# A change to a kernel

A Trainium2 kernel in raw Bass. Each change is traced through the code before it is run; then its result is given, and at the end why.

## The inputs

From the reference program:

~~~python
kernel_name = 'mk_decoder_postln_d2_seqx_r8_8a3c34'
~~~

The reference program's inputs, by name, type and shape:

~~~text
x: float32 [16, 128, 128]
ctx_2048: float32 [16, 128, 256]
mask_BxS2_fk1: float32 [16, 128]
L0_attn_norm_w: float32 [4, 128]
L0_attn_norm_b: float32 [4, 128]
L0_attn_in_proj_w: float32 [4, 512, 128]
L0_attn_conv_w: float32 [4, 256, 4]
L0_attn_conv_b: float32 [4, 256]
L0_attn_x_proj_w: float32 [4, 40, 256]
L0_attn_dt_proj_w: float32 [4, 256, 8]
L0_attn_dt_proj_b: float32 [4, 256]
L0_attn_A_log: float32 [4, 256, 16]
L0_attn_D: float32 [4, 256]
L0_attn_out_proj_w: float32 [4, 128, 256]
L0_attn_normf_w: float32 [128]
L0_attn_normf_b: float32 [128]
L0_xattn_W_src: float32 [256, 256]
L0_xattn_b_src: float32 [256]
L0_xattn_W_tgt: float32 [128, 128]
L0_xattn_b_tgt: float32 [128]
L0_xattn_W_out: float32 [128, 256]
L0_xattn_b_out: float32 [128]
L0_ffn_wqkv: float32 [2, 128, 1536]
L0_ffn_q_scale: float32 [2, 64]
L0_ffn_k_scale: float32 [2, 64]
L0_ffn_wo: float32 [2, 512, 128]
L0_ffn_ln_g: float32 [2, 128]
L0_ffn_ln_b: float32 [2, 128]
L0_ffn_w1: float32 [2, 128, 682]
L0_ffn_b1: float32 [2, 682]
L0_ffn_w2: float32 [2, 341, 128]
L0_ffn_b2: float32 [2, 128]
L1_attn_w_attn: float32 [384, 128]
L1_attn_b_attn: float32 [384]
L1_attn_w_proj: float32 [128, 128]
L1_attn_b_proj: float32 [128]
L1_xattn_Wq: float32 [128, 1024]
L1_xattn_Wkv: float32 [256, 2048]
L1_xattn_null_kv: float32 [2, 64]
L1_xattn_Wout: float32 [1024, 128]
L1_xattn_ln_scale: float32 [128]
L1_xattn_ln_bias: float32 [128]
L1_ffn_ln_g: float32 [128]
L1_ffn_ln_b: float32 [128]
L1_ffn_w1: float32 [512, 128]
L1_ffn_w2: float32 [128, 512]
~~~

## The kernel

This version passes the check below. Parts that the changes do not touch are left out, as marked.

~~~python
from contextlib import ExitStack
import numpy as np
import concourse.bass as bass
from concourse import mybir
ALU = mybir.AluOpType
ACT = mybir.ActivationFunctionType
F32 = mybir.dt.float32
BF16 = mybir.dt.bfloat16
U16 = mybir.dt.uint16
U32 = mybir.dt.uint32
AX = mybir.AxisListType
P = 128
NB = 16
T = 128
C = 128
BANK = 512
QB = 4
QT = QB * T
# ... lines 19 to 21 left out
MD = 256
MC = MD // P
DS = 16
DR = 8
XPM = 2 * DS + DR
M_IN = 0
M_XP = M_IN + 2 * MD
M_DT = M_XP + MC * XPM
M_CB = M_DT + MD
M_DB = M_CB + MC
M_NW = M_DB + MC
M_NB = M_NW + 1
# ... lines 34 to 39 left out
def quadratic():
    quad = 1.0 / 3 - 3.0 / 8 * TINY
    root = quad ** 0.5
    shift = (-0.5 + 9.0 / 64 * TINY ** 2) / (2 * root)
    return root, shift, 1.0 - TINY ** 3 / 128 - shift ** 2
# ... lines 45 to 48 left out
    def sb(self, name, shape, dt=F32):
        return self.ctx.enter_context(self.nc.sbuf_tensor(f"{self.tag}_{name}", shape, dt))
# ... lines 51 to 67 left out
def ln_stats(dve, chain, tiles, stats, mv, mv_ready):
    for j, t in enumerate(tiles):
        last = dve.bn_stats(stats[:, j, :], t)
    chain.link(last)
    for j in range(len(tiles)):
        last = dve.bn_aggr(mv[:, j, :], stats[:, j, :])
    last.then_inc(mv_ready, 1)
# ... lines 75 to 79 left out
def ln_apply(dve, srcs, outs, mv, rstd):
    for j, (s, o) in enumerate(zip(srcs, outs)):
        last = dve.tensor_scalar(o, s, mv[:, j, 0:1], rstd[:, j:j + 1], ALU.subtract, ALU.mult)
    return last
class Weights:
    def __init__(self, nc, ctx, tag, w_dram, rows_dram=None):
        self.tag, self.w_dram, self.rows_dram = tag, w_dram, rows_dram
        self.W = ctx.enter_context(nc.sbuf_tensor(tag + "_W", [P, w_dram.shape[1]], F32))
# ... lines 88 to 96 left out
def load_constants(nc, k, x, cst):
    with ExitStack() as ctx:
# ... lines 99 to 101 left out
        with nc.Block() as block:
            @block.sync
            def _(sp):
                sp.dma_start(k["X"][:, :, :], x).then_inc(loaded, 16)
                sp.dma_start(k["ident"][:, :], cst["mats"][:, 0:P]).then_inc(loaded, 16)
# ... lines 107 to 109 left out
            def _(dve):
                dve.memset(k["neghalf"][:, :], -0.5).then_inc(cast, 1)
                dve.memset(k["vertex"][:, :], quadratic()[1]).then_inc(cast, 1)
                dve.memset(k["tiny"][:, :], TINY).then_inc(cast, 1)
                dve.wait_ge(loaded, 64)
                dve.tensor_copy(k["identb"][:, :], k["ident"][:, :]).then_inc(cast, 1)
# ... lines 116 to 118 left out
def mamba_phase(nc, k, w_dram, taps_dram, next_weights):
    R, ident, neghalf = k["R"], k["ident"], k["neghalf"]
    NQ = NB // QB
    NK = MC * DS
    LAG = 3
    PROJECT_AT = LAG + 8
    OUT_AT = LAG + 10
    SLOTS = 4
    STEPS = 2 * MC
    NC = DS // 2
    H_SLOTS = 6
    rows_dram = nc.dram_tensor("m_rows_dram", [2, 2 * DS, QT], F32)
    with ExitStack() as ctx:
# ... lines 132 to 135 left out
        hT = s.sb("hT", [P, QB, T + 3])
        taps = s.sb("taps", [P, MC, 4, P])
        convw = s.sb("convw", [P, MC, 4, P])
        v = s.sb("v", [XPM, QT])
        ab = s.sb("ab", [P, MC, QT])
        rl = s.sb("rl", [P, MC, QT])
        se = s.sb("se", [P, MC, QT])
        small = s.sb("small", [P, MC, QT])
        center = s.sb("center", [P, QB])
        zs = s.sb("zs", [P, 3, MC, QT])
        u = s.sb("u", [P, 3, MC, QT])
        dt = s.sb("dt", [P, 2, MC, QT])
        dtu1 = s.sb("dtu1", [P, 2, QT])
        dBu1 = s.sb("dBu1", [P, 4, QT])
# ... lines 150 to 155 stand in the diff
        stats = s.sb("stats", [P, QB, 6])
        mv = s.sb("mv", [P, QB, 2])
        rstd = s.sb("rstd", [P, QB])
        ps = s.banks()
# ... lines 160 to 170 stand in the diff
        cols = lambda lay, a, n: Wp[:, lay, a:a + n]
        inw = [cols(lay, M_IN, 2 * MD) for lay in range(2)]
        xpw = [cols(lay, M_XP, MC * XPM).rearrange("p (k c) -> p k c", k=MC) for lay in range(2)]
        dtw = [cols(lay, M_DT, MD) for lay in range(2)]
        al = [cols(lay, M_AL, MC * DS).rearrange("p (k c) -> p k c", k=MC) for lay in range(2)]
        outw = Ws[:, M_OUT - M_WP:M_OUT - M_WP + MC * C].rearrange("p (k c) -> p k c", k=MC)
        tokens = lambda t: t.rearrange("p (b t) -> p b t", b=QB)
# ... lines 178 to 191 stand in the diff
            eng.wait_ge(q["a_done"], n)
            return ring_bank(n)
        held = [None]
        layer_slot = lambda j: (j + 1) // NQ % 2
        def ahead_tensor(pe, ar, w, i, j, to, three):
            if w == "turn":
                pe.wait_ge(q["xn_ready"], j + 1)
                bank = ar.fill(pe)
                for b in range(QB):
# ... lines 201 to 207 stand in the diff
                if tap == 0:
                    held[0] = ar.fill(pe)
# ... lines 210 to 249 stand in the diff
                act.activation(se[:, i, :], ab[:, i, :], ACT.Exp, scale=-1.0).then_inc(q["se_ready"], 1)
# ... lines 251 to 258 stand in the diff
                if j >= 1:
                    act.wait_ge(q["dA0_ready"], DS * j)
                    act.wait_ge(q["dA1_ready"], DS * j)
                act.activation(dt[:, to, i, :], se[:, i, :], ACT.Ln, bias=1.0).then_inc(q["log_ready"], 1)
            elif w == "apply":
                act.wait_ge(q["center_ready"], j + 1)
                for b in range(QB):
                    ins = act.activation(xn[:, b, :], R[:, quad * QB + b, :], ACT.Identity, bias=center[:, b:b + 1], scale=rstd[:, b:b + 1])
                ins.then_inc(q["xn_ready"], 1)
        def ahead_pool(pool, w, i, j, to, three):
            if w == "convw":
                pool.wait_ge(q["w_loaded"], 32 * max((j + 1) // NQ, 1))
                by_tap = inw[layer_slot(j)][:, 0:MD].rearrange("p (c e) -> p c e", c=MC).unsqueeze(2)
                pool.tensor_tensor(convw[:, :, :, :], taps[:, :, :, :], bc(by_tap, [P, MC, 4, P]), ALU.mult).then_inc(q["convw_ready"], 1)
            elif w == "rstd":
# ... lines 274 to 280 stand in the diff
            if w == "stats":
                ln_stats(dve, ch, tiles, stats, mv, q["mv_ready"])
            elif w == "center":
                dve.wait_ge(q["rstd_ready"], j + 1)
                dve.wait_ge(q["mv_ready"], j + 1)
                for b in range(QB):
                    ins = dve.tensor_scalar(center[:, b:b + 1], mv[:, b, 0:1], rstd[:, b:b + 1], -1.0, ALU.mult, ALU.mult)
# ... lines 288 to 306 stand in the diff
        in_order = [w for turn in sorted(AHEAD) for w in AHEAD[turn]]
        def decay(act, layer):
            if layer:
                act.wait_ge(q["w_loaded"], 32 * layer)
            count = max(layer, 1)
            act.activation(A[:, layer % 2, :, :], al[layer % 2], ACT.Exp).then_inc(q["exp_neg"], 1)
            act.wait_ge(q["exp_neg"], count)
            act.mul(A[:, layer % 2, :, :], A[:, layer % 2, :, :], -1.0).then_inc(q["A_ready"], 1)
        def load_ahead(sp, layer):
            sp.dma_start(Wp[:, layer % 2, :], w_dram[bass.ds(layer, 1), :, 0:M_WP].rearrange("l p w -> (l p) w")).then_inc(q["w_loaded"], 16)
            sp.dma_start(taps[:, :, :, :], taps_dram[bass.ds(layer, 1), :, :, :].rearrange("l c k e -> (l c) k e").partition_broadcast(P)).then_inc(q["w_loaded"], 16)
        def load_rows(sp, chunk, half):
            pair = 2 * (chunk % (DS // 2))
            src = rows_dram[half, :, :].rearrange("(k n) t -> k n t", k=2)[:, pair:pair + 2, :].rearrange("k n t -> k (n t)")
            sp.dma_start(rows[:, chunk % SLOTS, :, :], src.partition_broadcast(P)).then_inc(rows_in[chunk % SLOTS], 16)
        def rows_there(eng, g):
            chunk = g // STEPS
            if chunk >= 2:
# ... lines 325 to 334 stand in the diff
            END = QUADS * NK
            schedule = {}
            for j in range(ahead):
                for turn in sorted(AHEAD):
# ... lines 339 to 347 stand in the diff
                    def load_late(layer):
                        sp.dma_start(Ws[:, :], w_dram[bass.ds(layer, 1), :, M_WP:M_W].rearrange("l p w -> (l p) w")).then_inc(q["ws_loaded"], 16)
                    load_late(0)
                    for chunk in range(2, QUADS * NC):
                        f, m = divmod(chunk, NC)
# ... lines 353 to 359 stand in the diff
                            sp.wait_ge(q["a_used"], projected(f - 1))
                            load_late(layer)
                        if quad == 1 and m == 0 and layer == ML - 1:
                            next_weights.start(sp)
                        if chunk >= SLOTS:
# ... lines 365 to 371 stand in the diff
                    sp.wait_ge(q["ws_loaded"], 16 * ML)
                @block.vector
                def _(dve):
                    ch = Chain(dve, q["dve_step"])
                    def input_term(g):
                        f, i = divmod(g, NK)
                        if i % STEPS == 0:
                            rows_there(dve, g)
                        if i == 0 and f >= 1:
                            dve.wait_ge(q["dtu0_ready"], f)
                        if g >= MC:
                            dve.wait_ge(q["scan_done"], g - MC + 1)
# ... lines 384 to 390 stand in the diff
                    def output(f, c):
                        if f % NQ == 0 and c == 0:
                            dve.wait_ge(q["ws_loaded"], 16 * (f // NQ + 1))
                        dve.wait_ge(q["acc_done"], NK * (f + 1) - MC + c + 1)
                        dve.scalar_tensor_tensor(ps[:, c, :], u[:, f % 3, c, :], Ws[:, M_D - M_WP + c:M_D - M_WP + c + 1], ps[:, c, :], ALU.mult, ALU.add).then_inc(q["skipped"], 1)
                    def gate(f, c):
                        dve.wait_ge(q["skipped"], MC * f + c + 1)
                        dve.tensor_tensor(y[:, c, :], ps[:, c, :], zs[:, f % 3, c, :], ALU.mult).then_inc(q["y_ready"], 1)
                    input_term(0)
                    for g in range(END + OUT_AT + 1):
                        f, i = g // NK - 1, g % NK
                        if f >= 0 and i == LAG + 1:
                            output(f, 0)
                            output(f, 1)
                            gate(f, 0)
                            gate(f, 1)
                        if f >= 0 and i == OUT_AT:
                            dve.wait_ge(q["a_used"], projected(f) - 1)
                            dve.wait_ge(q["a_done"], projected(f))
                            tiles = R[:, f % NQ * QB:(f % NQ + 1) * QB, :]
                            out = ring_bank(projected(f)).rearrange("p (b c) -> p b c", b=QB)
                            dve.tensor_tensor(tiles, out, tiles, ALU.add).then_inc(q["a_used"], 1)
                        if g + 1 < END and (g + 1) % MC == 0:
                            input_term(g + 1)
                        if g < END:
                            scan(g)
                        for w, i, j in prepared(g):
                            if w == "stats" and j >= NQ - 1:
                                dve.wait_ge(q["a_used"], projected(j + 1 - NQ))
                            ahead_vector(dve, ch, w, i, j, (j + 1) % 2, (j + 1) % 3, (j + 1) % NQ)
                @block.gpsimd
# ... lines 422 to 427 stand in the diff
                            pool.wait_ge(q["dtu1_ready"], f)
                        if g // MC >= 4:
                            pool.wait_ge(q["scan_done"], g - 4 * MC + 1)
                        pool.tensor_tensor(term_of(g), dtu1[:, f % 2, :], row_of(g, 0), ALU.mult).then_inc(q["dbu1_done"], 1)
                    for g in range(1, 1 + 2 * MC, MC):
                        input_term(g)
                    for g in range(END):
                        pool.wait_ge(q["scan_done"], g + 1)
                        if g % STEPS == 0:
                            rows_there(pool, g)
                        if g >= 6:
                            pool.wait_ge(q["acc_done"], g - 5)
                        pool.tensor_tensor(hc[:, g % 6, :], h[:, g % H_SLOTS, :], row_of(g, 1), ALU.mult).then_inc(q["hc_done"], 1)
                        if g % MC == 0 and g + 5 < END:
                            input_term(g + 5)
                        for w, i, j in prepared(g):
# ... lines 444 to 446 left out
                def _(act):
                    def decays(g):
                        f, i = divmod(g, NK)
                        if f and i == 0 and f % NQ == 0:
                            act.wait_ge(q["A_ready"], f // NQ)
                        if i < MC and f >= 1:
                            act.wait_ge(q["dt_ready"], MC * (f - 1) + i + 1)
# ... lines 454 to 467 stand in the diff
                            ahead_scalar(act, w, i, j, (j + 1) % 2, (j + 1) % 3, (j + 1) % NQ)
                @block.tensor
                def _(pe):
                    ar = Ring(ps, RING_BANKS, q["a_done"], q["a_used"])
                    def summed(g):
                        f, i = divmod(g, NK)
                        pe.wait_ge(q["hc_done"], g + 1)
                        if f >= 1 and i < MC:
                            pe.wait_ge(q["y_ready"], MC * (f - 1) + i + 1)
                        pe.matmul(ps[:, g % MC, :], ident[:, :], hc[:, g % 6, :], start=(i < MC), stop=(i >= NK - MC)).then_inc(q["acc_done"], 1)
                    def project(f):
                        if f % NQ == 0:
                            pe.wait_ge(q["ws_loaded"], 16 * (f // NQ + 1))
                        pe.wait_ge(q["y_ready"], MC * (f + 1))
                        bank = ar.fill(pe)
                        for b in range(QB):
# ... lines 484 to 492 stand in the diff
                            if w == "in" and j % NQ == NQ - 1 and i == 0:
                                pe.wait_ge(q["w_loaded"], 32 * ((j + 1) // NQ))
                            if w == "conv" and j % NQ == NQ - 1 and i == 0:
                                pe.wait_ge(q["convw_ready"], (j + 1) // NQ)
                            ahead_tensor(pe, ar, w, i, j, (j + 1) % 2, (j + 1) % 3)
            s.barrier()
        with nc.Block(no_gpsimd_drain=True) as block:
            @block.sync
# ... lines 501 to 507 stand in the diff
                    load_rows(sp, chunk, 0)
                for slot in range(2):
                    sp.wait_ge(rows_in[slot], 16)
            @block.vector
# ... lines 512 to 522 stand in the diff
            def _(pool):
                for w, i in in_order:
                    ahead_pool(pool, w, i, 0, 0, 0)
            @block.scalar
            def _(act):
                act.wait_ge(q["w_loaded"], 32)
                decay(act, 0)
                for w, i in in_order:
                    ahead_scalar(act, w, i, 0, 0, 0, 0)
            @block.tensor
            def _(pe):
                ar = Ring(ps, RING_BANKS, q["a_done"], q["a_used"])
                pe.wait_ge(q["w_loaded"], 32)
                for w, i in in_order:
                    if w == "conv" and i == 0:
                        pe.wait_ge(q["convw_ready"], 1)
                    ahead_tensor(pe, ar, w, i, 0, 0, 0)
        s.barrier()
        all_layers()
class Ring:
    def __init__(self, ps, banks, done, used):
        self.ps, self.banks, self.done, self.used, self.n = ps, banks, done, used, 0
    def fill(self, pe):
        if self.n >= len(self.banks):
            pe.wait_ge(self.used, self.n - len(self.banks) + 1)
        self.n += 1
        return self.ps[:, self.banks[(self.n - 1) % len(self.banks)], :]
# ... lines 550 to 557 left out
ATT_SEMS = "scores_done scores_used probs_ready pt_done pt_used pv_done o_used".split()
def att_tensor(pe, q, ps, a, H, dh, G, mask, score_banks=(0, 1, 6), others=None, before_scores=None, before_values=None):
    NS = len(score_banks)
    def scores(h):
        bank = ps[:, score_banks[h % NS], :]
# ... lines 563 to 572 left out
    def transposed(h):
# ... lines 574 to 576 left out
        for b in range(QB):
            ins = pe.transpose(ps[:, PT_BANKS[h % 2], b * T:(b + 1) * T], a["prob"][:, h % NPR, b, 0:T], a["ident"][:, :])
        ins.then_inc(q["pt_done"], 1)
    def weighted(h):
        g, slot = h % G, (h // G) % 2
# ... lines 582 to 586 left out
        bank = ps[:, O_BANKS[slot], 0:QB * G * (dh + 1)].rearrange("p (b g d) -> p b g d", b=QB, g=G)
# ... lines 588 to 602 left out
def att_scalar(act, q, ps, a, H, scale, width, others=None):
    def to_sbuf(h):
# ... lines 605 to 607 left out
        act.copy(a["pT"][:, h % 2, :], ps[:, PT_BANKS[h % 2], :]).then_inc(q["pt_used"], 1)
    for h in range(H):
        act.wait_ge(q["scores_used"], h + 1)
        pr = a["prob"][:, h % NPR, :, 0:width]
        act.activation(pr, pr, ACT.Exp, scale=scale).then_inc(q["probs_ready"], 1)
# ... lines 613 to 617 left out
def att_vector(dve, chain, q, ps, a, H, dh, G, null=None, score_banks=(0, 1, 6), others=None):
    NS = len(score_banks)
    def finish(i):
# ... lines 621 to 624 left out
        if null is not None:
            dve.wait_ge(q["null_out"], i + 1)
            chain.link(dve.tensor_tensor(a["otmp"][:, :, :, :], o, null["part"][:, i % 2, :, :].unsqueeze(2), ALU.add))
# ... lines 628 to 630 left out
        dve.tensor_tensor(out, o[:, :, :, 0:dh], bc(a["rec"][:, :, 0:G].unsqueeze(3), [P, QB, G, dh]), ALU.mult).then_inc(q["o_used"], 1)
    done = 0
    for h in range(H):
# ... lines 634 to 648 left out
        dve.tensor_tensor(a["prob"][:, h % NPR, :, 0:T], s, bc(mx.unsqueeze(2), [P, QB, T]), ALU.subtract).then_inc(q["scores_used"], 1)
# ... lines 650 to 661 left out
def attention_phase(nc, k, d, kind):
    X, ident, neghalf = k["X"], k["ident"], k["neghalf"]
    H, dh, G = dict(cross0=(8, 16, 4), causal=(16, 8, 8), cross1=(16, 64, 1))[kind]
    scale = float(dh) ** -0.5
    HD = H * dh
    NC = HD // P
# ... lines 668 to 673 left out
    with ExitStack() as ctx:
# ... lines 675 to 701 left out
        ps = s.banks()
# ... lines 703 to 711 left out
        if kind == "cross1":
            a_ring = lambda: Ring(ps, (6, 7), q["a_done"], q["a_used"])
            hs = BANK // dh
            def schedule(now, before):
# ... lines 716 to 730 left out
                order = [w for h in range(-1, H + 1) for w in work[h] if w[0] != "y"]
# ... lines 732 to 735 left out
        def load_context(sp, quad):
            sp.dma_start(ctq[:, :, :], d["ctx"][:, :, bass.ds(quad * QT, QT)]).then_inc(q["ctx_loaded"], 16)
            if kind == "cross0":
                sp.dma_start(mrow[:, :], d["mask_r"][bass.ds(quad * QT, QT)].partition_broadcast(P)).then_inc(q["ctx_loaded"], 16)
        with nc.Block(no_gpsimd_drain=True) as block:
# ... lines 741 to 754 left out
            def _(dve):
                dve.memset(a["vo"][:, :, :, dh:dh + 1], 1.0).then_inc(q["init"], 1)
                if kind == "cross1":
                    dve.memset(nv[:, dh:dh + 1], 1.0).then_inc(q["init"], 1)
                    dve.memset(kz4[64:128, :, 0, :], 0.0).then_inc(q["init"], 1)
# ... lines 760 to 762 left out
                    dve.tensor_tensor(by_head(qn[:, :]), by_head(wq), bc(nk[:, :].unsqueeze(1), [P, H, dh]), ALU.mult).then_inc(q["dve_step"], 1)
                    dve.wait_ge(q["dve_step"], 1)
                    dve.tensor_reduce(wqn[:, :], by_head(qn[:, :]), AX.X, ALU.add).then_inc(q["init"], 1)
            @block.gpsimd
            def _(pool):
                if kind == "cross1":
                    pool.memset(kz4[0:64, :, 1, :], 0.0).then_inc(q["init"], 1)
        s.barrier()
        def run(quad, now, before, more=False):
            norms = (2 if kind == "cross1" else 1) if before else 0
            if kind == "cross1":
                order, work, at = schedule(now, before)
                null["at"] = lambda h: at[("n", 0)]
            with nc.Block(no_gpsimd_drain=True) as block:
                ahead = [] if before else d["ahead"]
                if KC == 2 and more or ahead:
                    @block.sync
                    def _(sp):
# ... lines 781 to 789 left out
                        else:
                            sp.wait_ge(q["a_used"], max(n for w, n in at.items() if w[0] in "kv"))
# ... lines 792 to 799 left out
                if kind == "cross1":
                    @block.tensor
                    def _(pe):
                        ar = a_ring()
                        def do(w):
# ... lines 805 to 809 left out
                            if w[0] == "y":
                                if ar.n:
                                    pe.wait_ge(q["a_used"], ar.n)
# ... lines 813 to 834 left out
                            ins.then_inc(q["a_done"], 1)
# ... lines 836 to 851 left out
                    def _(act):
                        ar = a_ring()
# ... lines 854 to 877 left out
                else:
                    @block.tensor
                    def _(pe):
                        ar, dr = a_ring(), d_ring()
                        if before:
                            project_out(pe, dr.fill(pe)).then_inc(q["d_done"], 1)
# ... lines 884 to 889 left out
                        ins.then_inc(q["a_done"], 1)
# ... lines 891 to 899 left out
                        pe.matmul(kring.fill(pe), wq, xT[:, :], start=True, stop=True).then_inc(kring.done, 1)
# ... lines 901 to 905 left out
                        ar.drained(pe)
# ... lines 907 to 918 left out
                        ins.then_inc(q["a_done"], 1)
                    if now:
                        @block.scalar
                        def _(act):
                            ar = a_ring()
                            act.copy(xT[:, :], ar.take(act)).then_inc(q["a_used"], 1)
                            if kind == "causal":
                                act.activation(kT[:, :], ar.take(act), ACT.Identity, bias=bk).then_inc(q["a_used"], 1)
                                act.activation(a["qT"][:, 0, :], ar.take(act), ACT.Identity, bias=bq).then_inc(q["a_used"], 1)
                            att_scalar(act, q, ps, a, H, scale, width)
                            act.copy(a["oT"][:, 0, :], ar.take(act)).then_inc(q["a_used"], 1)
                @block.gpsimd
                def _(pool):
                    def norm(j):
                        ln_rstd(pool, QB, mv, rstd, neghalf, 1e-6 if j + 1 < norms else 1e-5, q["mv_ready"], j + 1, q["pool_step"], j + 1, q["rstd_ready"])
                    if kind == "cross1" and now:
                        for h in range(H):
# ... lines 936 to 938 left out
                            pool.tensor_tensor(null["part"][:, h % 2, :, :], bc(a["prob"][:, h % NPR, :, T:T + 1], [P, QB, dh + 1]),
                                               bc(nv[:, :].unsqueeze(1), [P, QB, dh + 1]), ALU.mult).then_inc(q["null_out"], 1)
# ... lines 941 to 946 left out
                def _(dve):
# ... lines 948 to 950 left out
                    last = quad * QB - QB if now else quad * QB
# ... lines 952 to 997 left out
                    if kind != "cross1":
                        def split(h):
                            dve.tensor_scalar(a["kz"][:, h, :], kT[:, :], head(h), None, ALU.mult).then_inc(q["kz_ready"], 1)
# ... lines 1001 to 1031 left out
def join_phase(nc, k, tag, normf_dram=None):
    X, R, neghalf = k["X"], k["R"], k["neghalf"]
    NQ = NB // QB
    own = normf_dram is not None
    first = NQ if own else 0
    with ExitStack() as ctx:
# ... lines 1038 to 1046 left out
        order = ([("S", 0), ("S", 1), ("A", 0), ("S", 2), ("A", 1), ("S", 3), ("A", 2), ("J", 0), ("A", 3)] if own else [("J", 0)])
# ... lines 1048 to 1091 left out
FL, FH, FD, FHID, FHC = 2, 8, 64, 341, 3
# ... lines 1093 to 1098 left out
def local_phase(nc, k, w_dram, rows_dram, rot_dram):
    X, R, ident, neghalf, shift = k["X"], k["R"], k["ident"], k["neghalf"], k["shift"]
    H, dh, HD = FH, FD, FH * FD
    NC = HD // P
    with ExitStack() as ctx:
        s = Scope(nc, ctx, "f")
        W = s.sb("W", [P, F_W])
# ... lines 1106 to 1115 left out
        hT = s.sb("hT", [P, QT])
# ... lines 1117 to 1128 left out
        ps = s.banks()
# ... lines 1130 to 1145 left out
                dve.tensor_copy(R[:, :, :], X[:, :, :]).then_inc(q["init"], 1)
# ... lines 1147 to 1163 left out
        def vector_order(steps):
            order, held = [], []
# ... lines 1166 to 1174 left out
        def run(quad, now, before):
# ... lines 1176 to 1178 left out
            last = quad * QB - QB if now else quad * QB
            kz4 = a["kz"][:, :, :].rearrange("p (c e) t -> p c e t", e=2)
            with nc.Block(no_gpsimd_drain=True) as block:
                @block.tensor
                def _(pe):
                    ar, dr = a_ring(), d_ring()
                    def turn(tile_of):
# ... lines 1186 to 1242 left out
                def _(act):
                    ar = a_ring()
# ... lines 1245 to 1361 left out
                        dve.tensor_tensor(tab[:, 2 * w, :], rot[:, 2 * w, :], sc, ALU.mult).then_inc(q["init"], 1)
                        dve.tensor_tensor(tab[:, 2 * w + 1, 0:half], rot[:, 2 * w + 1, 0:half], sc[:, half:dh], ALU.mult).then_inc(q["init"], 1)
                        dve.tensor_tensor(tab[:, 2 * w + 1, half:dh], rot[:, 2 * w + 1, half:dh], sc[:, 0:half], ALU.mult).then_inc(q["init"], 1)
# ... lines 1365 to 1370 left out
QH = 512
# ... lines 1372 to 1378 left out
def abs_quantile(nc, k, s, tag, a, n, buf, small, ones, ps):
# ... lines 1380 to 1387 left out
    W = 256
# ... lines 1389 to 1495 left out
def quantised_mlp_phase(nc, k, weights, out):
    X, ident, neghalf = k["X"], k["ident"], k["neghalf"]
    N1, N2 = NB * T, QHC * NB * T
    with ExitStack() as ctx:
        s = Scope(nc, ctx, "q")
        W = weights.W
# ... lines 1502 to 1506 left out
        NQ = NB // QB
        xq = s.sb("xq", [P, NQ, QB, C])
        hT = s.sb("hT", [P, NQ, QT])
        hq = s.sb("hq", [P, N1], BF16)
        G = s.sb("G", [P, QHC, N1])
        buf = dict(hi=s.sb("hi", [P, N2], U16), lo=s.sb("lo", [P, N2], U16), junk=s.sb("junk", [P, N2], U16),
                   t=s.sb("t", [P, 2, N1]), m=s.sb("m", [P, 2, N1]))
        small = {x: s.sb(x, [P, 1]) for x in "cand pre total count signs step rank amax inv s unit most".split()}
        small.update(base=s.sb("base", [P, QHC]), lower=s.sb("lower", [P, QHC]), word=s.sb("word", [P, 2], U16),
                     mask=s.sb("mask", [P, 1], mybir.dt.uint32))
# ... lines 1517 to 1525 left out
        ps = s.banks()
# ... lines 1527 to 1553 left out
        with nc.Block(no_gpsimd_drain=True) as block:
# ... lines 1555 to 1579 left out
            def _(act):
                for n in range(NQ):
                    act.wait_ge(q["turned_done"], n + 1)
                    act.activation(hT[:, n, :], ps[:, n, :], ACT.Identity,
                                   bias=W[:, 2 * QH + 1:2 * QH + 2], scale=W[:, 2 * QH:2 * QH + 1]).then_inc(q["hT_ready"], 1)
# ... lines 1585 to 1660 left out
def program(nc, ins, out):
    with ExitStack() as ctx:
        sb = lambda n, shape, dt=F32: ctx.enter_context(nc.sbuf_tensor(n, shape, dt))
        k = dict(
            X=sb("X", [P, NB, C]), R=sb("R", [P, NB, C]), ident=sb("ident", [P, P]), shift=sb("shift", [P, P]),
# ... lines 1666 to 1684 left out
def layouts(i):
# ... lines 1686 to 1702 left out
    xp = i["L0_attn_x_proj_w"].transpose(0, 2, 1)
# ... lines 1704 to 1750 left out
    decay = ((hd + f(0.4 * FD)) / f(1.4 * FD))[None, :] ** power[:, None]
# ... lines 1752 to 1761 left out
    ins = {n: nc.dram_tensor(f"in_{n}", a.shape, mybir.dt.from_np(a.dtype), kind="ExternalInput").ap() for n, a in arrays.items()}
# ... lines 1763 to 1766 left out
~~~

## The check

Each version is built for the chip and then run in the instruction-level simulator with its race detector on. The run must end, and the outputs must be finite and agree with the reference within bounds. A version can fail by a data race, a semaphore race, a deadlock, NaN or inf, wrong values, a read of memory that it has not written, or a refusal by the build. The simulator fills memory that was never written with NaN and refuses most reads of bytes that still belong to an earlier tile.

## Change 1, to the kernel above

~~~diff
--- before.py
+++ after.py
@@ -150,6 +150,10 @@
         rows = s.sb("rows", [P, SLOTS, 2, 2 * QT])
         A = s.sb("A", [P, 2, MC, DS])
         dA0 = s.sb("dA0", [P, 3, QT])
+        dA1 = s.sb("dA1", [P, 2, QT])
+        BT = s.sb("BT", [P, 2, QB, XPM])
+        dtuT = s.sb("dtuT", [P, QB, P])
+        gT = s.sb("gT", [P, 2, QB, P])
         h = s.sb("h", [P, H_SLOTS, QT])
         hc = s.sb("hc", [P, 6, QT])
         y = s.sb("y", [P, MC, QT])
@@ -160,11 +164,18 @@
         names = ("w_loaded ws_loaded init dve_step exp_neg A_ready pool_step mv_ready rstd_ready xn_ready a_done a_used "
                  "convw_ready staged rows_in0 rows_in1 rows_in2 rows_in3 square_ready abs_ready relu_ready small_ready center_ready se_ready log_ready "
                  "dt_ready dtu0_ready dtu1_ready dbu0_done dbu1_done dA0_ready dA1_ready scan_done hc_done "
-                 "acc_done skipped y_ready ").split()
+                 "acc_done skipped y_ready back_ready back_done ").split()
         q = {n: s.sem(n) for n in names}
         DTU0_BANK, D0_BANK, DECAY1_BANKS = 2, 3, (6, 7)
-        decay_of = lambda g: dA0[:, g // MC % 3, :] if g % MC == 0 else ps[:, DECAY1_BANKS[g // MC % 2], :]
-        term_of = lambda g: ps[:, D0_BANK, :] if g % MC == 0 else dBu1[:, g // MC % 4, :]
+        bank1_of = lambda g: ps[:, DECAY1_BANKS[g // MC % 2], :]
+        def decay_of(g):
+            if g % MC == 0:
+                return dA0[:, g // MC % 3, :]
+            return dA1[:, backs(g) % 2, :] if back_of(g) else bank1_of(g)
+        def term_of(g):
+            if g % MC == 0:
+                return ps[:, D0_BANK, :]
+            return bank1_of(g) if back_of(g) else dBu1[:, g // MC % 4, :]
         row_of = lambda g, which: rows[:, g // STEPS % SLOTS, which, (g // MC % 2) * QT:(g // MC % 2 + 1) * QT]
         rows_in = [q[f"rows_in{slot}"] for slot in range(SLOTS)]
         RING_BANKS = (4, 5)
@@ -178,14 +189,19 @@
         AHEAD = {-14: [("stats", 0), ("rstd", 0)], -9: [("center", 0)], -8: [("apply", 0)], -6: [("turn", 0)],
                  -4: [("convw", 0), ("hT", 0)], -2: [("in", 0)], -1: [("in", 1)], 0: [("zc", 0)], 1: [("zc", 1), ("conv", 0)],
                  2: [("conv", 1)], 3: [("conv", 2), ("conv", 3)], 4: [("conv", 4), ("conv", 5)], 5: [("conv", 6)], 6: [("conv", 7)],
-                 8: [("gate", 0)], 11: [("decay", 0)], 12: [("xp", 0)], 15: [("proj", 0)], 16: [("dtp", 0), ("dtp", 1)], 18: [("soft", 0)],
+                 8: [("gate", 0)], 11: [("decay", 0)], 12: [("xp", 0)], 15: [("proj", 0)], 16: [("bt", 0), ("dtp", 0)], 17: [("btc", 0)], 18: [("dtp", 1), ("soft", 0)],
                  19: [("square", 0)], 20: [("soft", 1)], 21: [("square", 1)], 22: [("log", 0), ("series", 0)], 23: [("log", 1)],
-                 24: [("series", 1), ("pick", 0)], 25: [("add", 0), ("pick", 1)], 26: [("add", 1)], 27: [("dtu", 1)], 30: [("dtu", 0)]}
+                 24: [("series", 1), ("pick", 0)], 25: [("add", 0), ("pick", 1)], 26: [("add", 1)], 27: [("dtu", 1)], 28: [("dtt", 0)], 29: [("dttc", 0)], 30: [("dtu", 0)]}
         GATE = 8
-        OUT_AFTER = 1 + 2 * MC
-        RING = 8
-        def taken(j, n):
-            return RING * j + n + (j if n > OUT_AFTER else max(j - 1, 0))
+        BACK = {3: 3, 6: 5, 8: 12, 11: 14, 14: 25}
+        back_of = lambda g: g % MC == 1 and g % NK // MC in BACK
+        backs = lambda g: sum(1 for e in range(g + 1) if back_of(e))
+        order = {}
+        def numbered(items):
+            for item in items:
+                order[item] = len(order) + 1
+        fills = lambda w, i: w in ("turn", "in", "xp", "bt", "dtp", "dtt") or (w == "conv" and i % 4 == 0)
+        taken = lambda w, i, j: order[w, i, j]
         def ring_bank(n):
             return ps[:, RING_BANKS[(n - 1) % 2], :]
         def given(eng, n):
@@ -201,7 +217,7 @@
                     ins = pe.transpose(bank[:, b * T:(b + 1) * T], xn[:, b, :], ident[:, :])
                 ins.then_inc(q["a_done"], 1)
             elif w == "in":
-                pe.wait_ge(q["a_used"], taken(j, 1))
+                pe.wait_ge(q["a_used"], taken("turn", 0, j))
                 pe.matmul(ar.fill(pe), inw[layer_slot(j)][:, MD + i * P:MD + (i + 1) * P], hT[:, :, 3:], start=True, stop=True).then_inc(q["a_done"], 1)
             elif w == "conv":
                 c, tap = divmod(i, 4)
@@ -210,40 +226,52 @@
                 ins = pe.matmul(held[0], convw[:, c, tap, :], hT[:, :, tap:tap + T], start=(tap == 0), stop=(tap == 3))
                 if tap == 3:
                     ins.then_inc(q["a_done"], 1)
+            elif w == "bt":
+                pe.wait_ge(q["a_used"], taken("xp", 0, j))
+                bank = ar.fill(pe)
+                for b in range(QB):
+                    ins = pe.transpose(bank[:, b * XPM:(b + 1) * XPM], v[:, b * T:(b + 1) * T], ident[0:XPM, 0:XPM])
+                ins.then_inc(q["a_done"], 1)
+            elif w == "dtt":
+                pe.wait_ge(q["dtu1_ready"], j + 1)
+                bank = ar.fill(pe)
+                for b in range(QB):
+                    ins = pe.transpose(bank[:, b * P:(b + 1) * P], dtu1[:, to, b * T:(b + 1) * T], ident[:, :])
+                ins.then_inc(q["a_done"], 1)
             elif w == "xp":
-                pe.wait_ge(q["a_used"], taken(j, 1 + 2 * MC))
+                pe.wait_ge(q["a_used"], taken("conv", 4, j))
                 bank = ar.fill(pe)
                 for c in range(MC):
                     ins = pe.matmul(bank[0:XPM], xpw[layer_slot(j)][:, c, :], u[:, three, c, :], start=(c == 0), stop=(c == MC - 1))
                 ins.then_inc(q["a_done"], 1)
             elif w == "dtp":
-                pe.wait_ge(q["a_used"], taken(j, 6))
+                pe.wait_ge(q["a_used"], taken("xp", 0, j))
                 pe.matmul(ar.fill(pe), dtw[layer_slot(j)][0:XPM, i * P:(i + 1) * P], v[:, :], start=True, stop=True).then_inc(q["a_done"], 1)
         def ahead_scalar(act, w, i, j, to, three, quad):
             if w == "hT":
                 if j >= 1:
                     act.wait_ge(q["dt_ready"], MC * j)
-                act.activation(hT[:, :, 3:], tokens(given(act, taken(j, 1))), ACT.Identity, bias=cols(layer_slot(j), M_NB, 1), scale=cols(layer_slot(j), M_NW, 1)).then_inc(q["a_used"], 1)
+                act.activation(hT[:, :, 3:], tokens(given(act, taken("turn", 0, j))), ACT.Identity, bias=cols(layer_slot(j), M_NB, 1), scale=cols(layer_slot(j), M_NW, 1)).then_inc(q["a_used"], 1)
             elif w == "zc":
                 if j >= 2 and i == 0:
                     act.wait_ge(q["y_ready"], MC * (j - 1))
-                act.copy(zs[:, three, i, :], given(act, taken(j, 2 + i))).then_inc(q["a_used"], 1)
+                act.copy(zs[:, three, i, :], given(act, taken("in", i, j))).then_inc(q["a_used"], 1)
             elif w == "gate":
-                act.wait_ge(q["a_used"], taken(j, 1 + MC))
+                act.wait_ge(q["a_used"], taken("in", 1, j))
                 for c in range(MC):
                     act.activation(zs[:, three, c, :], zs[:, three, c, :], ACT.Silu)
                 for c in range(MC):
-                    act.activation(u[:, three, c, :], given(act, taken(j, 2 + MC + c)), ACT.Silu, bias=cols(layer_slot(j), M_CB + c, 1)).then_inc(q["a_used"], 1)
+                    act.activation(u[:, three, c, :], given(act, taken("conv", 4 * c, j)), ACT.Silu, bias=cols(layer_slot(j), M_CB + c, 1)).then_inc(q["a_used"], 1)
                 act.preload_act_table_set("natural_log_exp_and_others")
             elif w == "proj":
                 if j >= 1:
                     act.wait_ge(q["staged"], 16 * j)
-                act.wait_ge(q["a_used"], taken(j, 6) - 1)
-                act.copy(v[:, :], given(act, taken(j, 6))[0:XPM]).then_inc(q["a_used"], 1)
+                act.wait_ge(q["a_used"], taken("xp", 0, j) - 1)
+                act.copy(v[:, :], given(act, taken("xp", 0, j))[0:XPM]).then_inc(q["a_used"], 1)
             elif w == "soft":
                 if j >= 1:
                     act.wait_ge(q["dt_ready"], MC * j)
-                bank, bias = given(act, taken(j, 7 + i)), cols(layer_slot(j), M_DB + i, 1)
+                bank, bias = given(act, taken("dtp", i, j)), cols(layer_slot(j), M_DB + i, 1)
                 act.activation(ab[:, i, :], bank, ACT.Abs, bias=bias).then_inc(q["abs_ready"], 1)
                 act.activation(rl[:, i, :], bank, ACT.Relu, bias=bias).then_inc(q["relu_ready"], 1)
                 act.wait_ge(q["abs_ready"], MC * j + i + 1)
@@ -251,8 +279,12 @@
             elif w == "square":
                 act.wait_ge(q["se_ready"], MC * j + i + 1)
                 act.wait_ge(q["relu_ready"], MC * j + i + 1)
-                act.activation(ring_bank(taken(j, 7 + i)), se[:, i, :], ACT.Square, scale=quadratic()[0], bias=k["vertex"][:, :]).then_inc(q["square_ready"], 1)
+                act.activation(ring_bank(taken("dtp", i, j)), se[:, i, :], ACT.Square, scale=quadratic()[0], bias=k["vertex"][:, :]).then_inc(q["square_ready"], 1)
                 act.activation(small[:, i, :], se[:, i, :], ACT.Relu, scale=-1.0, bias=k["tiny"][:, :]).then_inc(q["small_ready"], 1)
+            elif w == "btc":
+                act.copy(BT[:, to, :, :], given(act, taken("bt", 0, j))[:, 0:QB * XPM].rearrange("p (b n) -> p b n", b=QB)).then_inc(q["a_used"], 1)
+            elif w == "dttc":
+                act.copy(dtuT[:, :, :], given(act, taken("dtt", 0, j)).rearrange("p (b c) -> p b c", b=QB)).then_inc(q["a_used"], 1)
             elif w == "decay" and j % NQ == NQ - 1:
                 decay(act, (j + 1) // NQ)
             elif w == "log":
@@ -274,7 +306,7 @@
                 ln_rstd(pool, QB, mv, rstd, neghalf, 1e-5, q["mv_ready"], j + 1, q["pool_step"], j + 1, q["rstd_ready"])
             elif w == "dtu" and i == 1:
                 pool.wait_ge(q["dt_ready"], MC * j + MC)
-                pool.wait_ge(q["a_used"], taken(j, 1 + 2 * MC))
+                pool.wait_ge(q["a_used"], taken("conv", 4, j))
                 pool.tensor_tensor(dtu1[:, to, :], dt[:, to, 1, :], u[:, three, 1, :], ALU.mult).then_inc(q["dtu1_ready"], 1)
         def ahead_vector(dve, ch, w, i, j, to, three, quad, first=False):
             tiles = [R[:, quad * QB + b, :] for b in range(QB)]
@@ -288,19 +320,19 @@
                 ins.then_inc(q["center_ready"], 1)
             elif w == "series":
                 dve.wait_ge(q["square_ready"], MC * j + i + 1)
-                bank = ring_bank(taken(j, 7 + i))
+                bank = ring_bank(taken("dtp", i, j))
                 ch.link(dve.scalar_tensor_tensor(bank, bank, quadratic()[2], se[:, i, :], ALU.add, ALU.mult))
             elif w == "pick":
                 dve.wait_ge(q["log_ready"], MC * j + i + 1)
                 dve.wait_ge(q["small_ready"], MC * j + i + 1)
-                dve.copy_predicated(dt[:, to, i, :], small[:, i, :].bitcast(U32), ring_bank(taken(j, 7 + i))).then_inc(q["a_used"], 1)
+                dve.copy_predicated(dt[:, to, i, :], small[:, i, :].bitcast(U32), ring_bank(taken("dtp", i, j))).then_inc(q["a_used"], 1)
             elif w == "add":
-                dve.wait_ge(q["a_used"], taken(j, 7 + i))
+                dve.wait_ge(q["a_used"], taken("dtp", i, j))
                 dve.wait_ge(q["relu_ready"], MC * j + i + 1)
                 dve.tensor_tensor(dt[:, to, i, :], dt[:, to, i, :], rl[:, i, :], ALU.add).then_inc(q["dt_ready"], 1)
             elif w == "dtu" and i == 0:
                 dve.wait_ge(q["dt_ready"], MC * j + 1)
-                dve.wait_ge(q["a_used"], taken(j, 1 + 2 * MC))
+                dve.wait_ge(q["a_used"], taken("conv", 4, j))
                 if not first:
                     dve.wait_ge(q["dbu0_done"], DS * (j + 1))
                 dve.tensor_tensor(ps[:, DTU0_BANK, :], dt[:, to, 0, :], u[:, three, 0, :], ALU.mult).then_inc(q["dtu0_ready"], 1)
@@ -325,10 +357,12 @@
                 eng.wait_ge(rows_in[chunk % SLOTS], 16 * (chunk // SLOTS + (chunk % SLOTS >= 2)))
         def rows_free(sp, chunk):
             sp.wait_ge(q["dbu0_done"], DS // NC * (chunk - SLOTS + 1))
-            sp.wait_ge(q["dbu1_done"], DS // NC * (chunk - SLOTS + 1))
+            last = STEPS * (chunk - SLOTS + 1)
+            sp.wait_ge(q["dbu1_done"], last // MC - backs(last - 1))
             sp.wait_ge(q["hc_done"], STEPS * (chunk - SLOTS + 1))
         def stage_rows(sp, half):
             sp.dma_start(rows_dram[half, :, :], v[0:2 * DS, :]).then_inc(q["staged"], 16)
+        numbered([(w, i, 0) for w, i in in_order if fills(w, i)])
         def all_layers():
             QUADS = ML * NQ
             ahead = QUADS - 1
@@ -339,9 +373,12 @@
                     at = turn if j or turn > GATE else (turn - min(AHEAD)) * (GATE + 2) // (GATE - min(AHEAD))
                     schedule.setdefault(NK * j + at, []).extend((w, i, j) for w, i in AHEAD[turn])
             prepared = lambda g: schedule.get(g, [])
-            def projected(f):
-                j = f + 1
-                return taken(j, OUT_AFTER) + 1 if j < ahead else RING * ahead + j
+            order.clear()
+            for g in range(END + PROJECT_AT + 1):
+                if g >= NK and g % NK == PROJECT_AT:
+                    numbered([("project", 0, g // NK - 1)])
+                numbered([item for item in prepared(g) if fills(*item[0:2])])
+            projected = lambda f: taken("project", 0, f)
             with nc.Block(no_gpsimd_drain=True) as block:
                 @block.sync
                 def _(sp):
@@ -353,7 +390,7 @@
                         layer, quad = divmod(f, NQ)
                         if quad == 1 and m == 1 and layer < ML - 1:
                             if layer:
-                                sp.wait_ge(q["a_used"], taken(layer * NQ - 2, RING))
+                                sp.wait_ge(q["a_used"], taken("dtp", 1, layer * NQ - 2))
                                 sp.wait_ge(q["convw_ready"], layer)
                             load_ahead(sp, layer + 1)
                         if quad == 0 and m == 7 and layer:
@@ -365,7 +402,7 @@
                             rows_free(sp, chunk)
                         load_rows(sp, chunk, f % 2)
                         if m == NC - 1 and f < ahead:
-                            sp.wait_ge(q["a_used"], taken(f, 6))
+                            sp.wait_ge(q["a_used"], taken("xp", 0, f))
                             stage_rows(sp, (f + 1) % 2)
                             sp.wait_ge(q["staged"], 16 * (f + 1))
                     next_weights.wait(sp)
@@ -384,7 +421,12 @@
                         dve.tensor_tensor(term_of(g), ps[:, DTU0_BANK, :], row_of(g, 0), ALU.mult).then_inc(q["dbu0_done"], 1)
                     def scan(g):
                         dve.wait_ge(q["dA0_ready" if g % MC == 0 else "dA1_ready"], g // MC + 1)
-                        dve.wait_ge(q["dbu0_done" if g % MC == 0 else "dbu1_done"], g // MC + 1)
+                        if back_of(g):
+                            dve.wait_ge(q["back_done"], backs(g))
+                        elif g % MC == 0:
+                            dve.wait_ge(q["dbu0_done"], g // MC + 1)
+                        else:
+                            dve.wait_ge(q["dbu1_done"], g // MC + 1 - backs(g))
                         if g >= H_SLOTS:
                             dve.wait_ge(q["hc_done"], g - H_SLOTS + 1)
                         dve.tensor_tensor_scan(h[:, g % H_SLOTS, :], decay_of(g), term_of(g), 0.0, ALU.mult, ALU.add).then_inc(q["scan_done"], 1)
@@ -422,6 +464,8 @@
                 def _(pool):
                     def input_term(g):
                         f, i = divmod(g, NK)
+                        if back_of(g):
+                            return
                         if i % STEPS == 1:
                             rows_there(pool, g)
                         if i == 1 and f >= 1:
@@ -454,14 +498,27 @@
                         behind = 3 * MC if g % MC == 0 else 2 * MC
                         if g >= behind:
                             act.wait_ge(q["scan_done"], g - behind + 1)
+                        if g >= behind and back_of(g - behind) and g % MC:
+                            act.mul(tokens(bank1_of(g))[:, :, 0:1], ident[:, 0:QB].unsqueeze(2), 0.0)
                         act.activation(tokens(decay_of(g))[:, :, 1:T], tokens(dt[:, f % 2, g % MC, :])[:, :, 1:T],
                                        ACT.Exp, scale=A[:, f // NQ % 2, g % MC, i // MC:i // MC + 1]).then_inc(q["dA0_ready" if g % MC == 0 else "dA1_ready"], 1)
+                    def scaled(g):
+                        f, n = g // NK, g % NK // MC
+                        slot = backs(g) % 2
+                        if backs(g) > 2:
+                            act.wait_ge(q["back_done"], backs(g) - 2)
+                        for b in range(QB):
+                            ins = act.activation(gT[:, slot, b, :], dtuT[:, b, :], ACT.Copy, scale=BT[:, f % 2, b, n:n + 1])
+                        ins.then_inc(q["back_ready"], 1)
                     for g in range(3):
                         decays(g)
                     for g in range(END):
                         ready = g + 4 if g % MC == 0 else g + 2
                         if ready < END:
                             decays(ready)
+                        for n, turn in BACK.items():
+                            if g % NK == turn:
+                                scaled(g - turn + MC * n + 1)
                         for w, i, j in prepared(g):
                             if w == "hT" and j % NQ == NQ - 1:
                                 act.wait_ge(q["w_loaded"], 32 * ((j + 1) // NQ))
@@ -484,9 +541,17 @@
                             for c in range(MC):
                                 ins = pe.matmul(bank[:, b * C:(b + 1) * C], y[:, c, b * T:(b + 1) * T], outw[:, c, :], start=(c == 0), stop=(c == MC - 1))
                         ins.then_inc(q["a_done"], 1)
+                    def turned_back(g):
+                        pe.wait_ge(q["back_ready"], backs(g))
+                        pe.wait_ge(q["scan_done"], g - 2 * MC + 1)
+                        for b in range(QB):
+                            ins = pe.transpose(bank1_of(g)[:, b * T:(b + 1) * T], gT[:, backs(g) % 2, b, :], ident[:, :])
+                        ins.then_inc(q["back_done"], 1)
                     for g in range(END + PROJECT_AT + 1):
                         if g >= NK and g % NK == PROJECT_AT:
                             project(g // NK - 1)
+                        if g + 1 < END and back_of(g + 1):
+                            turned_back(g + 1)
                         if LAG <= g < END + LAG:
                             summed(g - LAG)
                         for w, i, j in prepared(g):
@@ -501,7 +566,7 @@
             def _(sp):
                 load_ahead(sp, 0)
                 sp.wait_ge(q["w_loaded"], 32)
-                sp.wait_ge(q["a_used"], taken(0, 6))
+                sp.wait_ge(q["a_used"], taken("xp", 0, 0))
                 stage_rows(sp, 0)
                 sp.wait_ge(q["staged"], 16)
                 for chunk in range(2):
@@ -512,11 +577,12 @@
             def _(dve):
                 dve.memset(hT[:, :, 0:3], 0.0).then_inc(q["init"], 1)
                 dve.memset(dA0[:, :, :].rearrange("p s (b t) -> p s b t", b=QB)[:, :, :, 0:1], 0.0).then_inc(q["init"], 1)
+                dve.memset(dA1[:, :, :].rearrange("p s (b t) -> p s b t", b=QB)[:, :, :, 0:1], 0.0).then_inc(q["init"], 1)
                 for bank in DECAY1_BANKS:
                     dve.memset(tokens(ps[:, bank, :])[:, :, 0:1], 0.0).then_inc(q["init"], 1)
                 dve.wait_ge(q["w_loaded"], 32)
                 ch = Chain(dve, q["dve_step"])
-                dve.wait_ge(q["init"], 4)
+                dve.wait_ge(q["init"], 5)
                 for w, i in in_order:
                     ahead_vector(dve, ch, w, i, 0, 0, 0, 0, first=True)
             @block.gpsimd
~~~

### Trace

1. Hunks in order.
 - Buffers: adds SBUF `dA1` [P,2,QT], `BT` [P,2,QB,XPM], `dtuT` [P,QB,P], `gT` [P,2,QB,P].
 - Semaphores `back_ready`, `back_done`. `decay_of`/`term_of` swap places for "back" steps: decay in `dA1`, term in PSUM bank 6 or 7.
 - `AHEAD` gains `bt`, `btc`, `dtt`, `dttc`, and `dtp 1` moves to turn 18. `taken` becomes a lookup in `order`.
 - `ahead_tensor`: transposes `bt`, `dtt` into ring banks 4, 5. `ahead_scalar`: copies `btc`, `dttc`.
 - `rows_free`, `scan`, Pool `input_term`: `dbu1_done` now counts non-back steps only.
 - ACT: `act.mul` zeroing of column 0, and `scaled`. PE: `turned_back`.
 - Prologue: memset of `dA1`, `init` wait 5.

2. Space. `dA1` is 2*512*4 = 4096 B, `BT` 2*4*40*4 = 1280, `dtuT` 2048, `gT` 4096: 11520 B per partition. The phase total cannot be formed, since lines 132 to 135 and the program's tensors are left out.

3. Numbering. Prologue `order` runs over sorted turns with j=0: turn 1, in0 2, in1 3, conv0 4, conv4 5, xp 6, bt 7, dtp0 8, dtp1 9, dtt 10. Ten fills, two banks. `order.clear()` then renumbers from g=0 with `project` before the prepared items, as PE does: `project`, `turned_back`, `summed`, `prepared`. Does `a_done`/`a_used` restart? `all_layers` makes a fresh `Ring` with n=0, as before when j=0 in both places gave numbers from 1; `s.barrier()` stands between, and its body is left out. Old numbering used `taken(0,...)` from 1 in both, so a reset is implied.

4. Does any turn of the prologue break the alternate ring? Fill n waits `a_used >= n-1`, which is n-2+1 = n - len + 1 with the counter taken before increment: for n=3, self.n=2, wait 1. So fill n needs n-2 uses. Fill 8 (dtp0) needs 6 (xp used by proj) and also `taken("xp")`=6. Fill 9 (dtp1) needs 7: `btc`. ACT order: proj(15), btc(17), soft0(18). PE: bt(16), dtp0(16), dtp1(18). Then dtt (28) needs 8 uses, which pick0 supplies. ACT `dttc` waits `given(10)`. No cycle.

5. Are uses in number order? `a_used` increments: btc is 7 (ACT), pick0 8, pick1 9 (DVE), dttc 10 (ACT). `soft` and `square` do not increment. dttc waits a_done 10, which waits `dtu1_ready`, after `dt_ready`, after the picks. In number order. In the steady state `project` interleaves: PROJECT_AT = 11, OUT_AT = 13 on DVE. At i=11 `project(f)` is issued before prepared(i=11), which holds `decay` only, then xp at 12. So project sits between conv4 and xp. Project's `a_used` is by DVE after `wait a_used >= projected-1` and `a_done >= projected`. Then xp fill (projected+1) needs `a_used >= projected-1`, and `taken("conv",4,j)`=projected-1. Proj (15) waits `taken(xp)-1`=projected, so order holds.

6. btc versus its neighbours: btc waits a_done only, and proj on the same engine increments earlier in program order. Can btc's use be met by another increment? After xp's use on ACT, bt's btc is the next; DVE's next use is pick0, which needs log and soft on ACT after btc. Serial. Good.
 Turns for j+1 begin at turn -14 to -4 relative to its own NK: j's own "dtt" at 28, and j+1's "turn" at 26 of the same quad (NK=32, -6). So PE order: at g=32j+26 "turn"(j+1), at 28 both "hT"(j+1) and "dtt"(j), at 30 "in 0", at 31 "in 1". Numbering visits the same list, so turn is before dtt.
 Within j=0 of the main loop, turns up to GATE are stretched differently: at = (turn+14)*10//22, which gives turn → 3, in0 5, in1 5, conv0 6, conv4 8.

7. Use order there: turn(j+1)=N, dtt(j)=N+1. Uses: hT (ACT, g 28) and dttc (ACT, g 29), both ACT, in order. Fill N needs N-2 = dtp0's use; fill N+1 needs N-1 = dtp1's use. PE at g=28 blocks on `dtu1_ready`, Pool at 27, needing adds at 25 and 26. hT(j+1) on ACT waits `dt_ready >= MC*(j+1)`, the adds of j. `in 0` waits `taken("turn")`=N. Fill in0 = N+2 needs N. Does `hT`'s wait see only uses below it? a_used values: picks N-2, N-1, then hT N, dttc N+1. Every one ordered: picks precede adds precede hT. Then zc0 (turn 0 of j+1).
 One point: `in` waits `a_used >= N` and hT is the Nth; dttc is after hT on ACT. Closes.

8. Wait `add`: `a_used >= taken("dtp", i, j)`. For i=0 at g=25: value dtp0 = N-2, met by pick0. pick1 could also be what is counted, but DVE runs pick0, then at 25 add0 before pick1. Fine.

9. `dtuT` is single-slot. Writer `dttc` at turn 29 of quad j, for quad j+1's scans. Readers `scaled` at i=3, 5, 12, 14, 25 of the quad. All on ACT, with the last read at 25 before the write at 29. Same engine, in program order, and `dttc` also waits for `a_done` of `dtt`, which PE issues at 28 after `turned_back` of step 29 has waited for `back_ready`. `scaled` reads `dtuT` written by `dttc`; a same-engine read-after-write without a wait. The Trainium skill warns that on the Vector engine such a read can be stale, and that a ScalarE accumulator output used as the next `scale` is stale without a semaphore. Passing code holds in `gate` an unsynchronised `zs` Silu after `zc`, but that has `wait a_used >= taken("in",1,j)`, precisely that wait. `decay` likewise waits `exp_neg`, and `square` waits `se_ready` although `soft` is on ACT too. So the kernel itself orders same-engine RAW by semaphore.

10. Does `scaled` have any such wait? Its only wait is `back_done >= backs-2`, when backs > 2. Is there a transitive wait by ACT over `dttc`'s `a_used`? dttc is fill N+1 of quad j. After it ACT runs at i=30, 31 and i=0: `zc 0` waits `given(taken("in",0))` = a_done for fill N+2. PE fill N+2 needed a_used >= N only, not N+1. `zc 1` (i=1) waits a_done N+3, whose fill waited `a_used >= N+1`, which includes dttc. zc 1 in steady state falls on i=1, before `scaled` at i=3. So the a_done wait by ACT transitively covers dttc and also btc. For the quads with steady spacing, closed.
 First quad of the main loop (f=0): `dttc` ran in the prologue; `s.barrier()` closes it.
 For f=1: dttc of j=0 at g=29; j=1 uses true turns (j≥1), so zc1 at 33, scaled at 35. Closed.
 Last quad f = QUADS-1: ahead = QUADS-1, so j runs 0..QUADS-2; dttc for j=QUADS-2 is the last use and no zc follows. `scaled` in the last quad at i=3 reads `dtuT`. Which ACT waits stand between? ACT at i=29..31 and 0..3 of the last quad: `decays(g)` for g=32f-1 and from 32f+1 on, with waits `dt_ready` and `scan_done`.

11. Does `scan_done` cover dttc in the last quad? At `scaled` for i=3, f last: decays(ready) at g=32f+3 gives g+2=32f+5, waiting `scan_done >= 32f+5-4+1 = 32f+2`, i.e. scans through 32f+1. Those scans wait `dbu1_done`, `dbu0_done` and `dA*`. `dA1_ready` for g=32f+1 is produced by ACT at g=32f-1 (i=31), after dttc in program order: DVE waits on that later ACT increment. ACT completes in order as strict FIFO; so dA increments from after dttc, then scan, then ACT's wait: a detector that orders completion on an in-order engine sees the path dttc → decays(32f+1) → dA1_ready → scan → ACT wait. Semaphore increments attach to completion, and ACT FIFO completes in order; with increments of one engine in order, closed. The same path also covers earlier quads.

12. `gT` slots: `scaled` number m writes slot m%2, waits `back_done >= m-2`; PE transposes read it. backs(g) in `scaled` and `turned_back` use the same g: g - turn + 2n + 1. n=3 gives 7 at i=3; n=6: 13 at 5; n=8: 17 at 12; n=11: 23 at 14; n=14: 29 at 25. PE `turned_back(g+1)` runs at i=6, 12, 16, 22, 28. ACT `scaled` for 13 at i=5 precedes 7's transposition in time: slots 1 and 2, fine. 17 at i=12 (third) needs back 1 done. Good.

13. PSUM bank of `bank1_of(g)`: n%2. n=3: bank 7; 6: 6; 8: 6; 11: 7; 14: 6. `turned_back(g)` waits `scan_done >= g-3`, the scan of g-4, the last reader of that bank. `decays(g)` for a back step writes `dA1`. Next bank writer decays(g+4) waits `scan_done >= g+1`. The `back_done` scan wait closes the read. n=6 to 8 share bank 6: decays(17) is back and `back_of(13)`, so `act.mul` runs into bank 6 after scan 13, with no semaphore of its own; PE `turned_back(17)` waits `back_ready >= backs(17)` and `scan_done >= 14`. Is ACT's mul on bank 6 ordered against the PE transpose on bank 6?

14. Trace: decays(17) is called at ACT g=15 (15+2), waits `scan_done >= 14`, then `act.mul(tokens(bank1_of(17))...)` writes bank 6 column 0 and then activation into `dA1`. PE runs `turned_back(17)` at g=16, waiting `back_ready >= backs(17)` (given by `scaled` at ACT i=12, earlier than the mul at 15) and `scan_done >= 14`. Before that on PE, `summed(16-1-3=12)` waits `hc_done >= 13`, from scan 12. `summed(13)` follows only after `turned_back(17)`. PE prepared up to i=15 gives xp at 12 and at 15 only ACT's proj. So both PE and ACT are freed by the same scan 14 increment (scan index 13) and then write bank 6 on the same partitions and columns 0, 128, 256, 384. Nothing orders them. If mul lands last, the term's first column is zero and values are wrong; either way, the overlap is a write-write race on PSUM, and the Trainium skill names simultaneous TensorE and ScalarE access to one bank and quadrant a collision.

15. Does another wait save it? PE's next waits: at g=16 `bt` waits `taken("xp")`, after `turned_back` in order. `back_ready` 3 is from i=12. Is there a PE wait on ACT at i≥15? `hc_done` for g=12 stems from scan 12, whose dA0 came from ACT g=8. None. Back pairs two n apart are 6→8 only within a quad (3, 6, 8, 11, 14, and 14→3 spans 5). So the race occurs once per quad, f=0 on.

16. Remaining places. `rows_free` counts: `last//MC - backs(last-1)` matches non-back increments. `dbu1` slots wait `scan_done` by g only. `dA1` slot backs%2: decays(17) writes slot of 3, previous use two backs earlier, scan waited. `rows` B row unread for back steps, harmless. `v` read by `bt`: next `proj` write is a quad later, after bt's fill was used.

17. Weighing: the riskiest and only open point is `act.mul` in decays(17) against `turned_back(17)`, both gated by the same `scan_done >= 14`. The forecast is a data race on PSUM bank 6.

Verdict before the run: it fails with a data race (chance of passing: 12 in 100).

### Result

The version failed with a data race.

~~~text
RaceCondition: Single-core race (core 0)
READ(m_rows) without proper synchronization with prior op WRITE(m_rows) that updates m_rows_in3 to 16, but this READ only waited on m_rows_in3 >= 0. The prior op is SDMA packets on HWDGE queue of SP (qSPDynamicHW) engines 0,1,2,3,4,5,6,7,8,9,10,11,12,13,14,15 (#11 on engine 0).
Prior Instruction I-293 :  SP DMACopy out=[dt.float32@m_rows_set+6144:[[8192, 128], [1024, 2], [1, 1024]]] in=[dt.float32@m_rows_dram_set+3072:[[0, 128], [8192, 2], [1, 1024]]] queue=qSPDynamicHW mode=Copy oob_is_err=True cce_op=AluOpType.bypass single_packet=False ant_dge_precooked=True  update:S[m_rows_in3]+=16
Current Instruction I-4341 :  PL TensorTensor wait:S[m_scan_done]>=8 out=[dt.float32@m_dBu1_set+1536:[[2048, 128], [1, 512]]] in=[dt.float32@m_dtu1_set:[[1024, 128], [1, 512]], dt.float32@m_rows_set+6656:[[8192, 128], [1, 512]]] op=AluOpType.mult  update:S[m_dbu1_done]++1
~~~

## Trying a fix

I-4341 is Pool's `input_term(15)`: its `scan_done` wait of 8 is 15 - 8 + 1, and it reads `rows` slot 3. I-293 is the load of chunk 3; a wait for its `m_rows_in3` increment to 16 makes the read safe. In Pool's `input_term`, `rows_there` runs only at `i % STEPS == 1`, which for chunk 3 is step 13. Step 13 is a back step (6 in `BACK`), and the new `return` skips the wait, although step 15 relies on it. Steps 17 and 29 lose theirs alike. The repair keeps the chunk wait on back steps, so it moves ahead of the `return`. A second printed fault, named in trace step 14, goes too: `decays(17)` zeroes bank 6 unordered against `turned_back(17)`. A back step needs no zeroed decay column there, so `act.mul` must skip it.

~~~diff
--- before.py
+++ after.py
@@ -465,8 +465,8 @@
                     def input_term(g):
                         f, i = divmod(g, NK)
+                        if i % STEPS == 1:
+                            rows_there(pool, g)
                         if back_of(g):
                             return
-                        if i % STEPS == 1:
-                            rows_there(pool, g)
                         if i == 1 and f >= 1:
                             pool.wait_ge(q["dtu1_ready"], f)
@@ -499,5 +499,5 @@
                         if g >= behind:
                             act.wait_ge(q["scan_done"], g - behind + 1)
-                        if g >= behind and back_of(g - behind) and g % MC:
+                        if g >= behind and back_of(g - behind) and g % MC and not back_of(g):
                             act.mul(tokens(bank1_of(g))[:, :, 0:1], ident[:, 0:QB].unsqueeze(2), 0.0)
                         act.activation(tokens(decay_of(g))[:, :, 1:T], tokens(dt[:, f % 2, g % MC, :])[:, :, 1:T],
~~~

Pool again waits for each chunk at its first odd step, before steps 15, 19 and 31 read it, and no semaphore count changes. Bank 6 is rezeroed by `decays(21)`, after scan 17, before the next decay there, while step 17's own decay keeps its zero column in `dA1`. The remaining risk is a further fault hidden behind this one, chiefly the unsemaphored ACT reads of `dtuT`; the path through `scan_done` seems to cover them, so a pass is likelier. Chance of passing: 82 in 100.

The patched version passed the check.

The run confirms the chunk wait's new place: the race on `m_rows` is gone, no other fault shows, and the patched version was not run on a chip. The patch cures the fault and gives up nothing of the change; no further place calls for mending. The bank 6 hunk was never run alone, so no run proves that it was needed, though the code shows no order between the two writes.

## Why change 1 failed

One call of `rows_there` at a chunk's first odd step has to cover both its odd steps. Before the change no step returned early, so that call always ran. Pool's own `rows_there(pool, 12)` for the C rows comes two turns too late, since `input_term(15)` is issued at g=10. On a chip an early read may take stale bytes: the Trainium skill's DMA page says that data has landed only at the full count.

The trace in hindsight. The forecast was right by a wrong cause: the message names `rows`, not PSUM bank 6. Step 16 passed the deciding place: "`rows` B row unread for back steps, harmless" misses that the skipped call also served the next odd step. So step 17's "only open point" is false.

Step 12's "slots 1 and 2" should be 1 and 0, since the slot is `backs(g) % 2`. Step 4's first "`a_used >= n-1`" is also false: fill n waits for n-2, as the same step then finds. Step 6 lists `hT` in the PE order, but it runs on ACT. Step 10 calls `dttc` of the last j "the last use", but DVE still raises `a_used` for the projections after it. None of these changes the outcome.

The bank 6 finding in steps 13 to 15 stands by the code. No message has shown it, since the failing run stopped at `rows` first; the patched version removes it with `not back_of(g)`. Step 3 rested on the left-out lines of `s.barrier()`.

To carry over. When an early return is added to a routine that waits once per group of steps, check whether a skipped step carried the wait that a later step of the same group relies on.
